# Tensor-engine waits, warm-up count and first-tile matmul order in the split-float32r autoencoder kernel

A Trainium2 kernel in raw Bass, reviewed for correctness before it was run.

## The reference

~~~python
import numpy as np
import jax
import jax.numpy as jnp
def _softmax(x, axis=-1):
    return jax.nn.softmax(x, axis=axis)
def _gelu(x):
    return jax.nn.gelu(x, approximate=True)
def _silu(x):
    return jax.nn.silu(x)
def _sigmoid(x):
    return jax.nn.sigmoid(x)
def _layernorm(x, axis=-1, eps=1e-05):
    m = jnp.mean(x, axis=axis, keepdims=True)
    v = jnp.var(x, axis=axis, keepdims=True)
    return (x - m) / jnp.sqrt(v + eps)
def _scatter_add(tgt, idx, src, axis=0):
    return tgt.at[idx].add(src)
def _segment_sum(src, seg, n):
    return jax.ops.segment_sum(src, seg, n)
kernel_name = 'mk_rec_standalone_d1_rec_r8_7edb0b'
def setup_inputs(seed: int=0):
    np.random.seed(seed)
    _w = jnp.asarray
    def _rec_inputs():
        import jax
        import jax.numpy as jnp
        _rk = jax.random.key(seed)
        r_x = -0.000520686 + 1.00062 * jax.random.normal(jax.random.fold_in(_rk, 1), (512, 2, 1024), jnp.float32)
        return r_x
    r_x = _rec_inputs()
    def _L0_rec_setup():
        import jax, jax.numpy as jnp
        import numpy as np
        B, L, D, F = (1024, 2, 1024, 4096)
        key = jax.random.key(seed)
        k1, k2, k3 = jax.random.split(key, 3)
        scale = 1.0 / np.sqrt(D)
        x = jax.random.normal(k1, (B, L, D), dtype=jnp.float32)
        W_enc = jax.random.normal(k2, (L, D, F), dtype=jnp.float32) * scale
        b_enc = jnp.zeros((F,), dtype=jnp.float32)
        W_dec = jax.random.normal(k3, (L, F, D), dtype=jnp.float32) * scale
        b_dec = jnp.zeros((L, D), dtype=jnp.float32)
        return {'x': x, 'W_enc': W_enc, 'b_enc': b_enc, 'W_dec': W_dec, 'b_dec': b_dec}
    _L0_rec_all = _L0_rec_setup()
    _L0_rec_in = {k: v for k, v in _L0_rec_all.items() if k in ('W_enc', 'b_enc', 'W_dec', 'b_dec')}
    del _L0_rec_all
    return {'r_x': r_x, 'L0_rec_W_enc': _L0_rec_in['W_enc'], 'L0_rec_b_enc': _L0_rec_in['b_enc'], 'L0_rec_W_dec': _L0_rec_in['W_dec'], 'L0_rec_b_dec': _L0_rec_in['b_dec']}
def reference(r_x, L0_rec_W_enc, L0_rec_b_enc, L0_rec_W_dec, L0_rec_b_dec):
    import jax
    import jax.numpy as jnp
    def _L0_rec_ref(x, W_enc, b_enc, W_dec, b_dec):
        import jax, jax.numpy as jnp
        import numpy as np
        B, L, D, F = (1024, 2, 1024, 4096)
        f = jax.nn.relu(jnp.einsum('bld,ldf->bf', x, W_enc) + b_enc)
        x_hat = jnp.einsum('bf,lfd->bld', f, W_dec) + b_dec
        return x_hat
    y = _L0_rec_ref(r_x, L0_rec_W_enc, L0_rec_b_enc, L0_rec_W_dec, L0_rec_b_dec)
    return y
_drawn_inputs = setup_inputs
def setup_inputs(seed=0):
    import zlib
    import numpy as np
    out = dict(_drawn_inputs(seed))
    spreads = {'L0_rec_b_enc': (0.0, 0.1), 'L0_rec_b_dec': (0.0, 0.1)}
    factors = {}
    for name, (base, spread) in spreads.items():
        noise = np.random.default_rng([zlib.crc32(name.encode()), seed]).standard_normal(out[name].shape)
        drawn = base * np.exp(spread * noise) if base else spread * noise
        out[name] = jnp.asarray(drawn.astype(out[name].dtype))
    for name, factor in factors.items():
        out[name] = (out[name] * factor).astype(out[name].dtype)
    return out
~~~

## The kernel before

This version passed the check below.

~~~python
from contextlib import ExitStack
import concourse.bass as bass
from concourse import mybir
def autoencoder_kernel(nc, xT, w_enc, b_enc, w_dec, b_dec, outT):
    F32 = mybir.dt.float32
    F32R = mybir.dt.float32r
    ACT = mybir.ActivationFunctionType
    ALU = mybir.AluOpType
    P = 128
    K, B = xT.shape
    LAYERS, F, D = w_dec.shape
    BANKS = 8
    W = BANKS * P
    ENC_K, DEC_K = K // P, F // P
    ENC_PASSES, DEC_PASSES = F // W, LAYERS * D // W
    assert D == W and B == 512
    SPLIT = 4
    RAW = 8
    AHEAD = SPLIT - 1
    assert ENC_K % RAW == 0 and DEC_K % RAW == 0 and RAW % SPLIT == 0
    PIECES = 4
    PIECE = W // PIECES
    WARM = 8
    ENC_ROUNDS, DEC_ROUNDS = ENC_K // RAW, DEC_K // RAW
    DEC_FIRST = ENC_PASSES * ENC_ROUNDS
    w_enc = w_enc.rearrange("l d f -> (l d) f")
    with ExitStack() as ctx:
        def sbuf(name, shape, dt=F32):
            return ctx.enter_context(nc.sbuf_tensor(name, shape, dt))
        def sem(name):
            return ctx.enter_context(nc.semaphore(name))
        x_sb = sbuf("x_sb", [P, ENC_K, B])
        f_sb = sbuf("f_sb", [P, DEC_K, B])
        w_raw = sbuf("w_raw", [P, RAW, W])
        w_hi = sbuf("w_hi", [P, SPLIT, W], F32R)
        w_lo = sbuf("w_lo", [P, SPLIT, W], F32R)
        v_hi = sbuf("v_hi", [P, SPLIT, B], F32R)
        v_lo = sbuf("v_lo", [P, SPLIT, B], F32R)
        out_sb = sbuf("out_sb", [P, BANKS, B])
        zeros = sbuf("zeros", [P, B], mybir.dt.bfloat16)
        b_enc_sb = sbuf("b_enc_sb", [P, DEC_K])
        b_dec_sb = sbuf("b_dec_sb", [P, DEC_PASSES * BANKS])
        sums = ctx.enter_context(nc.psum_tensor("sums", [P, BANKS, B], F32))
        w_loaded = [sem(f"w_loaded{s}") for s in range(RAW)]
        x_loaded = [sem(f"x_loaded{j}") for j in range(ENC_K)]
        bias_loaded = sem("bias_loaded")
        piece_loaded = [sem(f"piece_loaded{q}") for q in range(PIECES - 1)]
        hi_begun = sem("hi_begun")
        hi_helped = sem("hi_helped")
        lo_begun = sem("lo_begun")
        zeros_set = sem("zeros_set")
        hi_done = sem("hi_done")
        lo_done = sem("lo_done")
        tile_multiplied = sem("tile_multiplied")
        bank_drained = sem("bank_drained")
        stored = [sem(f"stored{m}") for m in range(BANKS)]
        block = ctx.enter_context(nc.Block())
        @block.sync
        def _(sp):
            def load_w(src, rounds, j):
                if type(rounds) is not int or rounds * RAW + j >= RAW:
                    sp.wait_ge(lo_done, rounds * RAW + (j - RAW + 1))
                sp.dma_start(w_raw[:, j % RAW, :], src).then_inc(w_loaded[j % RAW], 16)
            def store(h):
                for m in range(BANKS):
                    sp.wait_ge(bank_drained, (ENC_PASSES + h) * BANKS + m + 1)
                    row = (h * BANKS + m) * P
                    sp.dma_start(outT[row:row + P, :], out_sb[:, m, :]).then_inc(stored[m], 16)
            for j in range(ENC_K):
                sp.dma_start(x_sb[:, j, :], xT[j * P:(j + 1) * P, :]).then_inc(x_loaded[j], 16)
                if j > 0:
                    load_w(w_enc[j * P:(j + 1) * P, 0:W], 0, j)
                else:
                    for q in range(PIECES):
                        cols = slice(q * PIECE, (q + 1) * PIECE)
                        sp.dma_start(w_raw[:, 0, cols], w_enc[0:P, cols]).then_inc(
                            piece_loaded[q] if q < PIECES - 1 else w_loaded[0], 16)
            sp.dma_start(b_enc_sb[:], b_enc).then_inc(bias_loaded, 16)
            sp.dma_start(b_dec_sb[:], b_dec).then_inc(bias_loaded, 16)
            with sp.Fori(1, ENC_PASSES) as g:
                for j in range(ENC_K):
                    load_w(w_enc[j * P:(j + 1) * P, bass.ds(g * W, W)], g * ENC_ROUNDS, j)
            for h in range(DEC_PASSES):
                first = DEC_FIRST + h * DEC_ROUNDS
                for j in range(RAW):
                    load_w(w_dec[h, j * P:(j + 1) * P, :], first, j)
                if h > 0:
                    store(h - 1)
                with sp.Fori(1, DEC_ROUNDS) as r:
                    for j in range(RAW):
                        load_w(w_dec[h, bass.ds(r * (RAW * P) + j * P, P), :], r + first, j)
            store(DEC_PASSES - 1)
            for m in range(BANKS):
                sp.wait_ge(stored[m], DEC_PASSES * 16)
        @block.scalar
        def _(act):
            def hi(v, rounds, j):
                act.wait_ge(w_loaded[j % RAW], (rounds + (j // RAW + 1)) * 16)
                if type(rounds) is not int or rounds * RAW + j >= SPLIT:
                    act.wait_ge(tile_multiplied, rounds * (RAW * BANKS) + (j + 1 - SPLIT) * BANKS)
                nc.scalar.copy(v_hi[:, j % SPLIT, :], v)
                nc.scalar.copy(w_hi[:, j % SPLIT, :], w_raw[:, j % RAW, :]).then_inc(hi_done, 1)
            def hi_x(rounds, j):
                act.wait_ge(x_loaded[j], 16)
                hi(x_sb[:, j, :], rounds, j)
            def drain_encoder(g, rounds):
                act.wait_ge(bias_loaded, 32)
                for m in range(BANKS):
                    act.wait_ge(tile_multiplied, rounds * (RAW * BANKS) + (m + 1 - BANKS))
                    tile = g * BANKS + m
                    nc.scalar.activation(f_sb[:, bass.ds(tile, 1), :], sums[:, m:m + 1, :], ACT.Relu,
                                         bias=b_enc_sb[:, bass.ds(tile, 1)]).then_inc(bank_drained, 1)
            def drain_decoder(h):
                rounds = DEC_FIRST + (h + 1) * DEC_ROUNDS
                for m in range(BANKS):
                    act.wait_ge(tile_multiplied, rounds * (RAW * BANKS) + (m + 1 - BANKS))
                    if h > 0:
                        act.wait_ge(stored[m], h * 16)
                    tile = h * BANKS + m
                    nc.scalar.activation(out_sb[:, m, :], sums[:, m, :], ACT.Identity,
                                         bias=b_dec_sb[:, tile:tile + 1]).then_inc(bank_drained, 1)
            act.wait_ge(x_loaded[0], 16)
            nc.scalar.copy(v_hi[:, 0, 0:B // 2], x_sb[:, 0, 0:B // 2]).then_inc(hi_begun, 1)
            for q in range(1, PIECES):
                cols = slice(q * PIECE, (q + 1) * PIECE)
                act.wait_ge(piece_loaded[q] if q < PIECES - 1 else w_loaded[0], 16)
                nc.scalar.copy(w_hi[:, 0, cols], w_raw[:, 0, cols]).then_inc(
                    hi_begun if q < PIECES - 1 else hi_done, 1)
            for j in range(1, SPLIT):
                hi_x(0, j)
            with act.Fori(0, ENC_PASSES - 1) as g:
                for j in range(SPLIT, ENC_K):
                    hi_x(g * ENC_ROUNDS, j)
                for j in range(AHEAD):
                    hi_x((g + 1) * ENC_ROUNDS, j)
                drain_encoder(g, (g + 1) * ENC_ROUNDS)
                hi_x((g + 1) * ENC_ROUNDS, AHEAD)
            for j in range(SPLIT, ENC_K):
                hi_x((ENC_PASSES - 1) * ENC_ROUNDS, j)
            act.wait_ge(bank_drained, (ENC_PASSES - 1) * BANKS)
            for j in range(AHEAD):
                hi(f_sb[:, j, :], DEC_FIRST, j)
            drain_encoder(ENC_PASSES - 1, DEC_FIRST)
            act.wait_ge(bank_drained, ENC_PASSES * BANKS)
            for h in range(DEC_PASSES):
                first = DEC_FIRST + h * DEC_ROUNDS
                for j in range(AHEAD, RAW):
                    hi(f_sb[:, j, :], first, j)
                with act.Fori(1, DEC_ROUNDS) as r:
                    for j in range(RAW):
                        hi(f_sb[:, bass.ds(r * RAW + j, 1), :], r + first, j)
                if h + 1 < DEC_PASSES:
                    for j in range(AHEAD):
                        hi(f_sb[:, j, :], first + DEC_ROUNDS, j)
                drain_decoder(h)
        @block.vector
        def _(dve):
            def lo(v, rounds, j):
                dve.wait_ge(hi_done, rounds * RAW + (j + 1))
                nc.vector.tensor_tensor(v_lo[:, j % SPLIT, :], v, v_hi[:, j % SPLIT, :].bitcast(F32),
                                        ALU.subtract)
                nc.vector.tensor_tensor(w_lo[:, j % SPLIT, :], w_raw[:, j % RAW, :],
                                        w_hi[:, j % SPLIT, :].bitcast(F32),
                                        ALU.subtract).then_inc(lo_done, 1)
            nc.vector.memset(zeros[:], 0.0).then_inc(zeros_set, 1)
            dve.wait_ge(piece_loaded[0], 16)
            nc.vector.tensor_copy(w_hi[:, 0, 0:PIECE], w_raw[:, 0, 0:PIECE]).then_inc(hi_helped, 1)
            dve.wait_ge(x_loaded[0], 16)
            nc.vector.tensor_copy(v_hi[:, 0, B // 2:], x_sb[:, 0, B // 2:]).then_inc(hi_helped, 1)
            dve.wait_ge(hi_begun, 1)
            dve.wait_ge(hi_helped, 2)
            nc.vector.tensor_tensor(v_lo[:, 0, :], x_sb[:, 0, :], v_hi[:, 0, :].bitcast(F32),
                                    ALU.subtract).then_inc(lo_begun, 1)
            for q in range(PIECES):
                cols = slice(q * PIECE, (q + 1) * PIECE)
                if 0 < q < PIECES - 1:
                    dve.wait_ge(hi_begun, q + 1)
                elif q == PIECES - 1:
                    dve.wait_ge(hi_done, 1)
                nc.vector.tensor_tensor(w_lo[:, 0, cols], w_raw[:, 0, cols], w_hi[:, 0, cols].bitcast(F32),
                                        ALU.subtract).then_inc(lo_begun if q < PIECES - 1 else lo_done, 1)
            for j in range(1, ENC_K):
                lo(x_sb[:, j, :], 0, j)
            with dve.Fori(1, ENC_PASSES) as g:
                for j in range(ENC_K):
                    lo(x_sb[:, j, :], g * ENC_ROUNDS, j)
            for h in range(DEC_PASSES):
                first = DEC_FIRST + h * DEC_ROUNDS
                with dve.Fori(0, DEC_ROUNDS) as r:
                    for j in range(RAW):
                        lo(f_sb[:, bass.ds(r * RAW + j, 1), :], r + first, j)
        @block.tensor
        def _(pe):
            def multiply(rounds, j, start=False, stop=False, drained=None):
                pe.wait_ge(hi_done, rounds * RAW + (j + 1))
                pe.wait_ge(lo_done, rounds * RAW + (j + 1))
                s = j % SPLIT
                for m in range(BANKS):
                    if drained is not None:
                        pe.wait_ge(bank_drained, drained + (m + 1))
                    cols = slice(m * P, (m + 1) * P)
                    out = sums[:, m, :]
                    nc.tensor.matmul(out, w_hi[:, s, cols], v_hi[:, s, :], start=start, stop=False)
                    nc.tensor.matmul(out, w_hi[:, s, cols], v_lo[:, s, :], start=False, stop=False)
                    nc.tensor.matmul(out, w_lo[:, s, cols], v_hi[:, s, :], start=False,
                                     stop=stop).then_inc(tile_multiplied, 1)
            pe.wait_ge(zeros_set, 1)
            for _ in range(WARM):
                nc.tensor.matmul(sums[:, BANKS - 1, :], zeros[:, 0:P], zeros[:], start=True, stop=True)
            for m in range(BANKS):
                q = m * P // PIECE
                if m == 0:
                    pe.wait_ge(hi_helped, 2)
                if q < PIECES - 1:
                    pe.wait_ge(hi_begun, q + 1)
                else:
                    pe.wait_ge(hi_done, 1)
                cols = slice(m * P, (m + 1) * P)
                out = sums[:, m, :]
                nc.tensor.matmul(out, w_hi[:, 0, cols], v_hi[:, 0, :], start=True, stop=False)
                if m == 0:
                    pe.wait_ge(lo_begun, 1)
                nc.tensor.matmul(out, w_hi[:, 0, cols], v_lo[:, 0, :], start=False, stop=False)
                if q < PIECES - 1:
                    pe.wait_ge(lo_begun, q + 2)
                else:
                    pe.wait_ge(lo_done, 1)
                nc.tensor.matmul(out, w_lo[:, 0, cols], v_hi[:, 0, :], start=False,
                                 stop=False).then_inc(tile_multiplied, 1)
            with pe.Fori(0, ENC_PASSES) as g:
                for j in range(1, ENC_K):
                    multiply(g * ENC_ROUNDS, j, stop=j == ENC_K - 1)
                multiply((g + 1) * ENC_ROUNDS, 0, start=True, drained=g * BANKS)
            for h in range(DEC_PASSES):
                first = DEC_FIRST + h * DEC_ROUNDS
                if h > 0:
                    multiply(first, 0, start=True, drained=(ENC_PASSES + h - 1) * BANKS)
                for j in range(1, RAW):
                    multiply(first, j)
                with pe.Fori(1, DEC_ROUNDS - 1) as r:
                    for j in range(RAW):
                        multiply(r + first, j)
                for j in range(RAW):
                    multiply(first + DEC_ROUNDS - 1, j, stop=j == RAW - 1)
def kernel(r_x, L0_rec_W_enc, L0_rec_b_enc, L0_rec_W_dec, L0_rec_b_dec):
    import numpy as np
    import concourse.bacc as bacc
    from concourse.bass_utils import run_bass_kernel_spmd
    x, w_enc, b_enc, w_dec, b_dec = (np.asarray(a) for a in (
        r_x, L0_rec_W_enc, L0_rec_b_enc, L0_rec_W_dec, L0_rec_b_dec))
    batch, layers, width = x.shape
    arrays = {
        "xT": np.ascontiguousarray(x.reshape(batch, layers * width).T),
        "w_enc": np.ascontiguousarray(w_enc),
        "b_enc": np.ascontiguousarray(b_enc.reshape(-1, 128).T),
        "w_dec": np.ascontiguousarray(w_dec),
        "b_dec": np.ascontiguousarray(b_dec.reshape(-1, 128).T),
    }
    nc = bacc.Bacc("TRN2", target_bir_lowering=False, num_devices=1)
    args = [nc.dram_tensor(name, a.shape, mybir.dt.from_np(a.dtype), kind="ExternalInput").ap()
            for name, a in arrays.items()]
    out = nc.dram_tensor("outT", (layers * width, batch), mybir.dt.float32, kind="ExternalOutput").ap()
    autoencoder_kernel(nc, *args, out)
    result = run_bass_kernel_spmd(nc, [arrays], core_ids=[0])
    outT = result.results[0]["outT"]
    return np.ascontiguousarray(outT.T).reshape(batch, layers, width)
~~~

## The change

The change shortens the tensor engine's start and trims its waiting. Six warm-up matmuls replace eight. The first contraction tile is issued piece by piece, so both banks of a piece run their hi×hi products, then hi×lo, then lo×hi, and each wait is paid once per piece. In the steady state `multiply` waits only on `lo_done`, because the vector engine computes a low part only after the matching high part is finished.

~~~diff
--- before.py
+++ after.py
@@ -19,9 +19,9 @@
     AHEAD = SPLIT - 1
     assert ENC_K % RAW == 0 and DEC_K % RAW == 0 and RAW % SPLIT == 0
     PIECES = 4
     PIECE = W // PIECES
-    WARM = 8
+    WARM = 6
     ENC_ROUNDS, DEC_ROUNDS = ENC_K // RAW, DEC_K // RAW
     DEC_FIRST = ENC_PASSES * ENC_ROUNDS
     w_enc = w_enc.rearrange("l d f -> (l d) f")
     with ExitStack() as ctx:
@@ -191,9 +191,8 @@
                         lo(f_sb[:, bass.ds(r * RAW + j, 1), :], r + first, j)
         @block.tensor
         def _(pe):
             def multiply(rounds, j, start=False, stop=False, drained=None):
-                pe.wait_ge(hi_done, rounds * RAW + (j + 1))
                 pe.wait_ge(lo_done, rounds * RAW + (j + 1))
                 s = j % SPLIT
                 for m in range(BANKS):
                     if drained is not None:
@@ -206,28 +205,31 @@
                                      stop=stop).then_inc(tile_multiplied, 1)
             pe.wait_ge(zeros_set, 1)
             for _ in range(WARM):
                 nc.tensor.matmul(sums[:, BANKS - 1, :], zeros[:, 0:P], zeros[:], start=True, stop=True)
-            for m in range(BANKS):
-                q = m * P // PIECE
-                if m == 0:
+            for q in range(PIECES):
+                banks = range(q * PIECE // P, (q + 1) * PIECE // P)
+                if q == 0:
                     pe.wait_ge(hi_helped, 2)
                 if q < PIECES - 1:
                     pe.wait_ge(hi_begun, q + 1)
                 else:
                     pe.wait_ge(hi_done, 1)
-                cols = slice(m * P, (m + 1) * P)
-                out = sums[:, m, :]
-                nc.tensor.matmul(out, w_hi[:, 0, cols], v_hi[:, 0, :], start=True, stop=False)
-                if m == 0:
+                for m in banks:
+                    nc.tensor.matmul(sums[:, m, :], w_hi[:, 0, m * P:(m + 1) * P], v_hi[:, 0, :],
+                                     start=True, stop=False)
+                if q == 0:
                     pe.wait_ge(lo_begun, 1)
-                nc.tensor.matmul(out, w_hi[:, 0, cols], v_lo[:, 0, :], start=False, stop=False)
+                for m in banks:
+                    nc.tensor.matmul(sums[:, m, :], w_hi[:, 0, m * P:(m + 1) * P], v_lo[:, 0, :],
+                                     start=False, stop=False)
                 if q < PIECES - 1:
                     pe.wait_ge(lo_begun, q + 2)
                 else:
                     pe.wait_ge(lo_done, 1)
-                nc.tensor.matmul(out, w_lo[:, 0, cols], v_hi[:, 0, :], start=False,
-                                 stop=False).then_inc(tile_multiplied, 1)
+                for m in banks:
+                    nc.tensor.matmul(sums[:, m, :], w_lo[:, 0, m * P:(m + 1) * P], v_hi[:, 0, :],
+                                     start=False, stop=False).then_inc(tile_multiplied, 1)
             with pe.Fori(0, ENC_PASSES) as g:
                 for j in range(1, ENC_K):
                     multiply(g * ENC_ROUNDS, j, stop=j == ENC_K - 1)
                 multiply((g + 1) * ENC_ROUNDS, 0, start=True, drained=g * BANKS)
~~~

## The check

The check is the build for the chip, then a run in the instruction-level simulator with its race detector on. The run must end, and the outputs must be finite and agree with the reference within bounds. The ways it can end:

A. it passes
B. a data race: two accesses to the same memory (SBUF, PSUM or DRAM) that nothing orders, a PSUM bank conflict among them
C. a semaphore race: a wait that different increments can meet, or an increment or clear that is not ordered with a wait and can change what the wait sees
D. deadlock or hang: instructions wait on each other for ever, whether the build finds the cycle, the simulator stops, or the run times out
E. NaN or inf turns up in an output or on the way
F. wrong values: finite, but they differ from the reference by more than the check allows
G. a read of memory that was never written or still holds another tile's data, or an access out of bounds
H. the build refuses the kernel: no space, an operand or instruction that the hardware rules do not allow, or a check of the builder such as low-precision accumulation
I. the chip stops the program with an error

## The review, before the run

The sizes are ENC_K = 16, DEC_K = 32, ENC_PASSES = 4, DEC_PASSES = 2, RAW = 8, SPLIT = 4, PIECE = 256. Each piece therefore covers two PSUM banks.

**Removed wait on `hi_done` (least trusted place).** The matmuls in `multiply` read `w_hi` and `v_hi`, which ScalarE writes. They now wait only on `lo_done`, which VectorE increments.
- In `lo`, VectorE first runs `dve.wait_ge(hi_done, rounds * RAW + (j + 1))`. It then writes `v_lo` and `w_lo`, and the second write increments `lo_done`.
- The counts match one to one: tile n gives the nth increment of both semaphores. Both end at 4·16 + 2·32 = 128.
- `lo_done >= n` therefore implies `hi_done >= n`. The chain is ScalarE write, `hi_done`, VectorE, `lo_done`, TensorE.
- The ScalarE copy into `v_hi` carries no increment, but it precedes the `w_hi` copy on the same in-order engine. VectorE already relied on that.

The open question is whether the race detector follows a chain through a third engine. The version that passed already needed this:
- `load_w` overwrites `w_raw` after waiting only on `lo_done`, although ScalarE also reads that slot.
- VectorE rewrites `v_lo` after waiting only on `hi_done`, although TensorE reads the old contents. That order runs `tile_multiplied`, ScalarE, `hi_done`.

**Slot reuse.** ScalarE rewrites slot `j % SPLIT` after `tile_multiplied` reaches 8 per earlier tile. For j = 4 in pass 0 that value is 8. The last lo×hi matmul of a tile increments last, and it follows the `lo_done` wait, so VectorE's reads of that slot are covered too.

**First tile.** `banks` is {0,1}, {2,3}, {4,5}, {6,7}, so every bank appears once.
- q = 0: `hi_helped >= 2` covers VectorE's `w_hi` piece 0 and its half of `v_hi`. `hi_begun >= 1` covers ScalarE's half. `lo_begun >= 1` covers `v_lo`, and `lo_begun >= 2` covers `w_lo` piece 0.
- q = 1 and q = 2: `hi_begun >= 2` and `>= 3` cover `w_hi`. `lo_begun >= 3` and `>= 4` cover `w_lo`.
- q = 3: `hi_done >= 1` and `lo_done >= 1`.

These match the producers: `hi_begun` has 3 increments, `lo_begun` has 4, and the last piece goes to `hi_done` and `lo_done`. Each semaphore has one incrementing engine, so no wait can be met by a rival increment.

**`tile_multiplied`.** The first tile still gives eight increments, in bank order. The smallest value that gates slot reuse is 8. The first encoder drain waits for 121 to 128, which belong to tile 15. Those counts are unchanged.

**PSUM groups.** Each `sums[:, m, :]` is 512 fp32, exactly one 2 KiB bank. The Trainium skill's PSUM page says a starting matmul clears the written-bits of its own bank only, so two open groups in adjacent banks do not disturb each other. Per bank the order is still start hi×hi, then hi×lo, then lo×hi, so the sums are the same.

The warm-up writes zeros to bank 7 with start and stop, and the real start in bank 7 overwrites them later. Going from eight to six changes time only. `zeros_set` still guards the operand.

**Bank conflicts.** No other engine touches PSUM during the first tile. Later starts still wait on `bank_drained` per bank.

**Deadlock.** The producers of tile 0 never wait on TensorE. ScalarE first waits on it at j = 4, for a value the first tile delivers. Dropping a wait adds no cycle.

**Build, reads, numerics.** Operand shapes and dtypes are unchanged. The slices `m * P:(m + 1) * P` equal the old `cols`. No unwritten bytes are read, and the hi/lo arithmetic is untouched.

Chances: A 95%, B 2%, C 0.7%, D 0.5%, E 0.2%, F 0.7%, G 0.3%, H 0.4%, I 0.2%.

Forecast: A

## The result

The version passed the check.

## An earlier try

An earlier version of this change failed with a data race:

~~~text
PsumBankConflict: PSUM bank conflict (core 0): DVE READ(sums) and the earlier Activation READ(sums) both use PSUM bank 7, partitions 0-31, and nothing orders them: the earlier instruction is Activation instruction #306 and engine DVE is only synchronized with Activation instructions through #298. Two engines may not access one 2048-byte PSUM bank within the same 32-partition quadrant at the same time, reads included and whether or not their bytes overlap (here partitions 0-127 on Activation and 0-127 on DVE): the bank is one single-ported RAM per partition and the hardware does not arbitrate. On trn2 the NEFF runs to completion and NRT reports TRAINIUM_NC_ERROR_TYPE_PSUM_COLLISION (NRT_EXEC_COMPLETED_WITH_ERR, code 1004), a colliding read can return corrupted data and a colliding Activation or DVE write is mostly dropped; measured for every pairing of a PE write, an Activation read or write and a DVE read or write in one block, clean across quadrants and across banks. Order the two with a semaphore wait, or put them on different banks. (neuron-cc's scheduler fences such pairs, in a pass concourse does not run; Tile serializes the accesses to each PSUM bank.)
[cut]
~~~

From that version to this one:

~~~diff
--- before.py
+++ after.py
@@ -20,7 +20,7 @@
     assert ENC_K % RAW == 0 and DEC_K % RAW == 0 and RAW % SPLIT == 0
     PIECES = 4
     PIECE = W // PIECES
-    WARM = 8
+    WARM = 6
     ENC_ROUNDS, DEC_ROUNDS = ENC_K // RAW, DEC_K // RAW
     DEC_FIRST = ENC_PASSES * ENC_ROUNDS
     w_enc = w_enc.rearrange("l d f -> (l d) f")
@@ -54,8 +54,6 @@
         tile_multiplied = sem("tile_multiplied")
         bank_drained = sem("bank_drained")
         stored = [sem(f"stored{m}") for m in range(BANKS)]
-        right_drained = sem("right_drained")
-        right_stored = sem("right_stored")
         block = ctx.enter_context(nc.Block())
         @block.sync
         def _(sp):
@@ -63,8 +61,8 @@
                 if type(rounds) is not int or rounds * RAW + j >= RAW:
                     sp.wait_ge(lo_done, rounds * RAW + (j - RAW + 1))
                 sp.dma_start(w_raw[:, j % RAW, :], src).then_inc(w_loaded[j % RAW], 16)
-            def store(h, tiles=BANKS):
-                for m in range(tiles):
+            def store(h):
+                for m in range(BANKS):
                     sp.wait_ge(bank_drained, (ENC_PASSES + h) * BANKS + m + 1)
                     row = (h * BANKS + m) * P
                     sp.dma_start(outT[row:row + P, :], out_sb[:, m, :]).then_inc(stored[m], 16)
@@ -91,10 +89,7 @@
                 with sp.Fori(1, DEC_ROUNDS) as r:
                     for j in range(RAW):
                         load_w(w_dec[h, bass.ds(r * (RAW * P) + j * P, P), :], r + first, j)
-            store(DEC_PASSES - 1, BANKS - 1)
-            sp.wait_ge(bank_drained, (ENC_PASSES + DEC_PASSES) * BANKS)
-            sp.dma_start(outT[outT.shape[0] - P:, 0:B // 2], out_sb[:, BANKS - 1, 0:B // 2]).then_inc(
-                stored[BANKS - 1], 16)
+            store(DEC_PASSES - 1)
             for m in range(BANKS):
                 sp.wait_ge(stored[m], DEC_PASSES * 16)
         @block.scalar
@@ -122,8 +117,7 @@
                     if h > 0:
                         act.wait_ge(stored[m], h * 16)
                     tile = h * BANKS + m
-                    cols = slice(0, B // 2 if tile == DEC_PASSES * BANKS - 1 else B)
-                    nc.scalar.activation(out_sb[:, m, cols], sums[:, m, cols], ACT.Identity,
+                    nc.scalar.activation(out_sb[:, m, :], sums[:, m, :], ACT.Identity,
                                          bias=b_dec_sb[:, tile:tile + 1]).then_inc(bank_drained, 1)
             act.wait_ge(x_loaded[0], 16)
             nc.scalar.copy(v_hi[:, 0, 0:B // 2], x_sb[:, 0, 0:B // 2]).then_inc(hi_begun, 1)
@@ -159,10 +153,6 @@
                     for j in range(AHEAD):
                         hi(f_sb[:, j, :], first + DEC_ROUNDS, j)
                 drain_decoder(h)
-            act.wait_ge(right_drained, 1)
-            act.dma_start(outT[outT.shape[0] - P:, B // 2:], out_sb[:, BANKS - 1, B // 2:]).then_inc(
-                right_stored, 16)
-            act.wait_ge(right_stored, 16)
         @block.vector
         def _(dve):
             def lo(v, rounds, j):
@@ -199,11 +189,6 @@
                 with dve.Fori(0, DEC_ROUNDS) as r:
                     for j in range(RAW):
                         lo(f_sb[:, bass.ds(r * RAW + j, 1), :], r + first, j)
-            dve.wait_ge(tile_multiplied, (DEC_FIRST + DEC_PASSES * DEC_ROUNDS) * RAW * BANKS)
-            dve.wait_ge(stored[BANKS - 1], (DEC_PASSES - 1) * 16)
-            nc.vector.tensor_scalar(out_sb[:, BANKS - 1, B // 2:], sums[:, BANKS - 1, B // 2:],
-                                    b_dec_sb[:, DEC_PASSES * BANKS - 1:DEC_PASSES * BANKS], None,
-                                    ALU.add).then_inc(right_drained, 1)
         @block.tensor
         def _(pe):
             def multiply(rounds, j, start=False, stop=False, drained=None):
@@ -221,26 +206,29 @@
             pe.wait_ge(zeros_set, 1)
             for _ in range(WARM):
                 nc.tensor.matmul(sums[:, BANKS - 1, :], zeros[:, 0:P], zeros[:], start=True, stop=True)
-            for m in range(BANKS):
-                q = m * P // PIECE
-                if m == 0:
+            for q in range(PIECES):
+                banks = range(q * PIECE // P, (q + 1) * PIECE // P)
+                if q == 0:
                     pe.wait_ge(hi_helped, 2)
                 if q < PIECES - 1:
                     pe.wait_ge(hi_begun, q + 1)
                 else:
                     pe.wait_ge(hi_done, 1)
-                cols = slice(m * P, (m + 1) * P)
-                out = sums[:, m, :]
-                nc.tensor.matmul(out, w_hi[:, 0, cols], v_hi[:, 0, :], start=True, stop=False)
-                if m == 0:
+                for m in banks:
+                    nc.tensor.matmul(sums[:, m, :], w_hi[:, 0, m * P:(m + 1) * P], v_hi[:, 0, :],
+                                     start=True, stop=False)
+                if q == 0:
                     pe.wait_ge(lo_begun, 1)
-                nc.tensor.matmul(out, w_hi[:, 0, cols], v_lo[:, 0, :], start=False, stop=False)
+                for m in banks:
+                    nc.tensor.matmul(sums[:, m, :], w_hi[:, 0, m * P:(m + 1) * P], v_lo[:, 0, :],
+                                     start=False, stop=False)
                 if q < PIECES - 1:
                     pe.wait_ge(lo_begun, q + 2)
                 else:
                     pe.wait_ge(lo_done, 1)
-                nc.tensor.matmul(out, w_lo[:, 0, cols], v_hi[:, 0, :], start=False,
-                                 stop=False).then_inc(tile_multiplied, 1)
+                for m in banks:
+                    nc.tensor.matmul(sums[:, m, :], w_lo[:, 0, m * P:(m + 1) * P], v_hi[:, 0, :],
+                                     start=False, stop=False).then_inc(tile_multiplied, 1)
             with pe.Fori(0, ENC_PASSES) as g:
                 for j in range(1, ENC_K):
                     multiply(g * ENC_ROUNDS, j, stop=j == ENC_K - 1)
~~~

## Which parts matter

Each of these was run through the same check:

- the change without its part at lines 195 to 195 (from `pe.wait_ge(hi_done, rounds * RAW + (j + 1))`) of the kernel before: passed the check

## Why

**The wait dropped from `multiply`.** TensorE reads `w_hi` and `v_hi`, which ScalarE writes, but it now waits only for `pe.wait_ge(lo_done, rounds * RAW + (j + 1))`.

The order comes through VectorE. In `lo`, `dve.wait_ge(hi_done, rounds * RAW + (j + 1))` stands before both subtractions, and the second one carries `.then_inc(lo_done, 1)`. Each tile gives one increment to each semaphore, and both end at 4·16 + 2·32 = 128. So `lo_done` at n implies `hi_done` at n.

The run that kept the `hi_done` wait passed, and this version passed without it. The wait was therefore redundant for the check. Had `lo` waited for one tile fewer, the implication would fail and TensorE could read a high part still being written (not run).

**The first tile.** VectorE increments `lo_begun` first for `v_lo`, then for `w_lo` pieces 0, 1 and 2. The regrouped code keeps this offset of one. `pe.wait_ge(lo_begun, 1)` guards the hi×lo products of piece 0, and `pe.wait_ge(lo_begun, q + 2)` guards the lo×hi products of pieces 0 to 2; those of piece 3 wait for `lo_done`. With `q + 1`, piece 0 could be multiplied as soon as `v_lo` existed, before its `w_lo` was written (not run).

In each piece the hi×hi products come before that piece's low-part waits. They therefore still need the `hi_helped`, `hi_begun` and `hi_done` waits, which the change keeps.

**Accumulation.** A piece is 256 columns, so `banks` holds two banks and both groups are started before either gets its second product. As in the kernel before, all eight groups then stay open until the last tile of the pass. Each `sums[:, m, :]` is 512 fp32, one whole 2 KiB bank. A start in bank m+1 cannot clear the written-bits of bank m. Inside each bank the order is still hi×hi with `start=True`, then hi×lo, then lo×hi. If the two groups had shared a bank, the second start would have made the first group's next product overwrite its sum (not run).

**Counts.** `tile_multiplied` still rises once per bank, on the lo×hi product, so the first tile still ends at 8. ScalarE's first slot reuse, at j = 4, waits for (4 + 1 − 4)·8 = 8. By then all 24 first-tile products have been issued and finished in order. An increment moved to an earlier product would have let ScalarE refill `v_hi` slot 0 while the lo×hi products were still reading it (not run).

**Warm-up.** The warm-up matmuls carry no increment, so six or eight leaves every count alone. Their zeros in bank 7 are replaced by the `start=True` product of that bank.

**Who touches PSUM.** Here only TensorE writes `sums` and only ScalarE reads it. The drain of bank m waits for the matching `tile_multiplied`, and the next start in that bank waits for `bank_drained`.

The earlier try broke this division. It gave the right half of the last bank to VectorE, with a `tensor_scalar` on `sums[:, BANKS - 1, B // 2:]`, while ScalarE drained the left half. VectorE waited for `tile_multiplied` and `stored`, but not for ScalarE's last drain of that bank. The columns were disjoint, yet the bank was the same, and the check reported bank 7. This version returns the whole bank to ScalarE and removes `right_drained` and `right_stored`.

The diff between the two versions does not touch `multiply`, so the earlier try already lacked the `hi_done` wait. The part of its report that is shown names only the two readers of bank 7.

**Not settled.** The new warm-up count and the regrouped first tile were not run separately from each other. No timing is shown.

## On a chip

The pass does not show that the kernel starts faster with six warm-up matmuls: the Trainium skill's page "TensorE: Matmul & The Clock Gate" says the clock gate watches a free-running window, so its phase at kernel start varies from run to run. After tile 0, `v_hi` and `v_lo` are also published only by the increment on the following copy or subtraction on the same engine; the kernel before did the same, and nothing shown measures that pairing on a chip.

## The review in hindsight

The forecast was right. The deciding step was "`lo_done >= n` therefore implies `hi_done >= n`", drawn from the wait inside `lo` and from one increment of each semaphore per tile, 128 in all. This version's pass without the wait agrees with it.

The review then asked whether the detector follows order through a third engine, and answered from the version already known to pass: `load_w` overwrites `w_raw` after waiting only on `lo_done`, although ScalarE reads that slot too. That precedent turned a plausible chain into a supported one.

The first-tile check was done with each producer's number of increments, including the `q + 2` offset of `lo_begun`. The PSUM check rested on one group per whole bank.

## What to carry to other kernels

Before a wait is removed as redundant, find the other engine's wait that implies it, and check that both semaphores rise once per item on every trip, the first one included. When matmuls are regrouped, recheck which increment each wait stands for, and that groups open together, each with its own `start=True`, lie in different PSUM banks or quadrants. Splitting a drain between two engines needs separate banks or quadrants, or a semaphore between the engines; disjoint columns of one bank are not enough, even when both engines only read it.
